# Placement, timing and PSUM columns of the second-layer alpha row transpose in the prologue

A Trainium2 kernel in raw Bass, reviewed for correctness before it was run.

## The reference

~~~python
import numpy as np
import jax
import jax.numpy as jnp
def _softmax(x, axis=-1):
    return jax.nn.softmax(x, axis=axis)
def _gelu(x):
    return jax.nn.gelu(x, approximate=True)
def _silu(x):
    return jax.nn.silu(x)
def _sigmoid(x):
    return jax.nn.sigmoid(x)
def _layernorm(x, axis=-1, eps=1e-05):
    m = jnp.mean(x, axis=axis, keepdims=True)
    v = jnp.var(x, axis=axis, keepdims=True)
    return (x - m) / jnp.sqrt(v + eps)
def _scatter_add(tgt, idx, src, axis=0):
    return tgt.at[idx].add(src)
def _segment_sum(src, seg, n):
    return jax.ops.segment_sum(src, seg, n)
kernel_name = 'mk_seq_postln_d1_jaxref_r4_cb6094'
def setup_inputs(seed: int=0):
    np.random.seed(seed)
    _w = jnp.asarray
    def _L0_attn_setup():
        import jax, jax.numpy as jnp
        import numpy as np
        B, T, D = (4, 1024, 256)
        def _rmsnorm(y, w):
            return y * jax.lax.rsqrt(jnp.mean(y * y, axis=-1, keepdims=True) + 1e-06) * w
        key = jax.random.key(seed)
        ks = jax.random.split(key, 6)
        std = np.sqrt(2.0 / D).astype(np.float32)
        return {'x': jax.random.normal(ks[0], (B, T, D), dtype=jnp.float32), 'Wr': jax.random.normal(ks[1], (D, D), dtype=jnp.float32) * std, 'Wk': jax.random.normal(ks[2], (D, D), dtype=jnp.float32) * std, 'Wv': jax.random.normal(ks[3], (D, D), dtype=jnp.float32) * std, 'Wo': jax.random.normal(ks[4], (D, D), dtype=jnp.float32) * std, 'decay': jnp.ones((D,), dtype=jnp.float32) * 0.99, 'ln_w': jnp.ones((D,), dtype=jnp.float32)}
    _L0_attn_in = _L0_attn_setup()
    def _L0_ffn_setup():
        import jax, jax.numpy as jnp
        import numpy as np
        def _binarize(w):
            alpha = jax.lax.stop_gradient(jnp.mean(jnp.abs(w), axis=1, keepdims=True))
            bw = alpha * jnp.sign(w)
            return w + jax.lax.stop_gradient(bw - w)
        key = jax.random.key(seed)
        k1, k2, k3, k4, k5 = jax.random.split(key, 5)
        D, H = (256, 1024)
        x = jax.random.normal(k1, (64, 196, D), dtype=jnp.float32)
        w1 = jax.random.normal(k2, (H, D), dtype=jnp.float32) * 0.02
        b1 = jax.random.normal(k3, (H,), dtype=jnp.float32) * 0.02
        w2 = jax.random.normal(k4, (D, H), dtype=jnp.float32) * 0.02
        b2 = jax.random.normal(k5, (D,), dtype=jnp.float32) * 0.02
        return {'x': x, 'w1': w1, 'b1': b1, 'w2': w2, 'b2': b2}
    _L0_ffn_in = _L0_ffn_setup()
    _d = {'L0_attn_x': _L0_attn_in['x'], 'L0_attn_Wr': _L0_attn_in['Wr'], 'L0_attn_Wk': _L0_attn_in['Wk'], 'L0_attn_Wv': _L0_attn_in['Wv'], 'L0_attn_Wo': _L0_attn_in['Wo'], 'L0_attn_decay': _L0_attn_in['decay'], 'L0_attn_ln_w': _L0_attn_in['ln_w'], 'L0_ffn_w1': _L0_ffn_in['w1'], 'L0_ffn_b1': _L0_ffn_in['b1'], 'L0_ffn_w2': _L0_ffn_in['w2'], 'L0_ffn_b2': _L0_ffn_in['b2']}
    _x0 = _d['L0_attn_x']
    _d['L0_attn_x'] = jax.random.normal(jax.random.fold_in(jax.random.key(seed), 1), (8, 2048, 256), dtype=_x0.dtype)
    del _x0
    return _d
def reference(L0_attn_x, L0_attn_Wr, L0_attn_Wk, L0_attn_Wv, L0_attn_Wo, L0_attn_decay, L0_attn_ln_w, L0_ffn_w1, L0_ffn_b1, L0_ffn_w2, L0_ffn_b2):
    def _L0_attn_ref(x, Wr, Wk, Wv, Wo, decay, ln_w):
        import jax, jax.numpy as jnp
        import numpy as np
        B, T, D = (4, 1024, 256)
        def _rmsnorm(y, w):
            return y * jax.lax.rsqrt(jnp.mean(y * y, axis=-1, keepdims=True) + 1e-06) * w
        Bsz, Tlen, Dm = x.shape
        r = jax.nn.sigmoid(jnp.einsum('btd,ed->bte', x, Wr))
        k = jnp.einsum('btd,ed->bte', x, Wk)
        v = jnp.einsum('btd,ed->bte', x, Wv)
        dec = jax.nn.sigmoid(decay)
        log_decay = jnp.log(jnp.clip(dec, 1e-07))
        t = jnp.arange(Tlen, dtype=x.dtype)[:, None]
        scale = jnp.exp(t * log_decay[None, :])
        kv = k * v
        cum = jnp.cumsum(kv / jnp.clip(scale, 1e-10)[None], axis=1)
        state = cum * scale[None]
        y = _rmsnorm(r * state, ln_w)
        return jnp.einsum('btd,ed->bte', y, Wo)
    def _L0_ffn_ref(x, w1, b1, w2, b2):
        import jax, jax.numpy as jnp
        import numpy as np
        def _binarize(w):
            alpha = jax.lax.stop_gradient(jnp.mean(jnp.abs(w), axis=1, keepdims=True))
            bw = alpha * jnp.sign(w)
            return w + jax.lax.stop_gradient(bw - w)
        bw1 = _binarize(w1)
        h = jnp.einsum('bsd,hd->bsh', x, bw1) + b1
        h = jax.nn.gelu(h, approximate=False)
        bw2 = _binarize(w2)
        out = jnp.einsum('bsh,dh->bsd', h, bw2) + b2
        return out
    x = L0_attn_x
    x = _layernorm(x + _L0_attn_ref(x, L0_attn_Wr, L0_attn_Wk, L0_attn_Wv, L0_attn_Wo, L0_attn_decay, L0_attn_ln_w), axis=-1)
    x = _layernorm(x + _L0_ffn_ref(x, L0_ffn_w1, L0_ffn_b1, L0_ffn_w2, L0_ffn_b2), axis=-1)
    return x
_drawn_inputs = setup_inputs
def setup_inputs(seed=0):
    import zlib
    import numpy as np
    out = dict(_drawn_inputs(seed))
    spreads = {'L0_attn_decay': (0.9900000095367432, 0.2), 'L0_attn_ln_w': (1.0, 0.2)}
    factors = {'L0_ffn_b1': 8.0, 'L0_ffn_b2': 2.923}
    for name, (base, spread) in spreads.items():
        noise = np.random.default_rng([zlib.crc32(name.encode()), seed]).standard_normal(out[name].shape)
        drawn = base * np.exp(spread * noise) if base else spread * noise
        out[name] = jnp.asarray(drawn.astype(out[name].dtype))
    for name, factor in factors.items():
        out[name] = (out[name] * factor).astype(out[name].dtype)
    return out
~~~

## The kernel before

This version passed the check below.

~~~python
import concourse.bass as bass
from concourse import mybir
from contextlib import ExitStack
P = 128
def postln_layer_kernel(nc, x, Wr, Wk, Wv, Wo, decay, ln_w, w1, b1, w2, b2, out):
    fp32, fp16, i32 = mybir.dt.float32, mybir.dt.float16, mybir.dt.int32
    ALU, ACT, AX = mybir.AluOpType, mybir.ActivationFunctionType, mybir.AxisListType
    RMAX = bass.bass_isa.ReduceOp.max
    B, T, D = x.shape
    H = w1.shape[0]
    CH = 512
    CPB = T // CH
    NCH = B * CPB
    TT = CH // P
    DC = D // P
    HC = H // P
    TOP = 16384.0
    X1S = 2048.0
    HTOP = 32768.0
    TINY = 1e-30
    EPS_RMS, EPS_LN = 1e-6, 1e-5
    CLIP_SCALE, LOG_CLIP = 1e-10, 23.025850929940457
    CLIP_DEC = 1e-7
    x_v = x.rearrange("b (c tt p) d -> (b c) p tt d", c=CPB, p=P)
    out_v = out.rearrange("b (c tt p) d -> (b c) p tt d", c=CPB, p=P)
    ctx = ExitStack()
    with ctx:
        def sb(name, shape, dt=fp32):
            return ctx.enter_context(nc.sbuf_tensor(name, shape, dt))
        def sem(name):
            return ctx.enter_context(nc.semaphore(name))
        ident = sb("ident", [P, P])
        ident16 = sb("ident16", [P, P], fp16)
        ones_col = sb("ones_col", [P, 1])
        ones_sq = sb("ones_sq", [P, P])
        proj_hi = sb("proj_hi", [P, 3, DC, D], fp16)
        proj_lo = sb("proj_lo", [P, 3, DC, D], fp16)
        woT = sb("woT", [P, DC, D])
        w1T = sb("w1T", [P, DC, H], fp16)
        w2T = sb("w2T", [P, HC, D], fp16)
        f1_scale = sb("f1_scale", [P, HC])
        b1c = sb("b1c", [P, HC])
        b2r = sb("b2r", [P, D])
        alpha2r = sb("alpha2r", [P, D])
        hid_scale = sb("hid_scale", [P, 1])
        decay_f = sb("decay_f", [P, DC, CH])
        clip_g = sb("clip_g", [P, DC, T])
        w_inv = sb("w_inv", [P, 3])
        proj_in = sb("proj_in", [P, 3, DC, D])
        wo_in = sb("wo_in", [P, DC, D])
        w1_in = sb("w1_in", [P, HC, D])
        w2_in = sb("w2_in", [P, DC, H])
        w1_sgn = sb("w1_sgn", [P, HC, D], fp16)
        w2_sgn = sb("w2_sgn", [P, DC, H], fp16)
        steps = sb("steps", [P, T])
        lnw_c = sb("lnw_c", [P, DC])
        dec_c = sb("dec_c", [P, 3, DC])
        log_clip = sb("log_clip", [P, 1])
        w_max = sb("w_max", [P, 4])
        w_amax = sb("w_amax", [P, 4])
        w_scl = sb("w_scl", [P, 4])
        alpha1 = sb("alpha1", [P, HC])
        alpha2 = sb("alpha2", [P, DC])
        hid_bound = sb("hid_bound", [P, 2, HC])
        alpha2_sq = sb("alpha2_sq", [P, DC, P])
        x_in = [sb(f"x_in{n}", [P, TT, D]) for n in range(CPB)]
        x_max = sb("x_max", [P, CPB, 2])
        x_scl = sb("x_scl", [P, CPB, 5])
        x_hi = sb("x_hi", [P, DC, CH], fp16)
        x_lo = sb("x_lo", [P, DC, CH], fp16)
        r_tanh = sb("r_tanh", [P, DC, CH])
        k_sb = sb("k_sb", [P, DC, CH])
        kv = sb("kv", [P, DC, CH])
        kvg = sb("kvg", [P, DC, CH])
        state = [sb(f"state{n}", [P, DC, CH]) for n in range(2)]
        y = sb("y", [P, DC, CH])
        y_sq = sb("y_sq", [P, DC, CH])
        y_sqs = sb("y_sqs", [P, CH])
        ms = sb("ms", [P, TT])
        rms = sb("rms", [P, TT])
        u = sb("u", [P, TT, D])
        u_st = sb("u_st", [P, TT, 6])
        u_mv = sb("u_mv", [P, TT, 2])
        u_ve = sb("u_ve", [P, TT])
        u_rstd = sb("u_rstd", [P, TT])
        x1 = sb("x1", [P, TT, D])
        x1b = [sb(f"x1b{n}", [P, TT, D]) for n in range(2)]
        x1_hi = sb("x1_hi", [P, DC, CH], fp16)
        x1_lo = sb("x1_lo", [P, DC, CH], fp16)
        hid = sb("hid", [P, HC, CH])
        hid_hi = sb("hid_hi", [P, HC, CH], fp16)
        hid_lo = sb("hid_lo", [P, HC, CH], fp16)
        z = [sb(f"z{n}", [P, TT, D]) for n in range(2)]
        z_st = sb("z_st", [P, TT, 6])
        z_mv = sb("z_mv", [P, TT, 2])
        z_ve = sb("z_ve", [P, TT])
        z_rstd = sb("z_rstd", [P, TT])
        z_out = [sb(f"z_out{n}", [P, TT, D]) for n in range(2)]
        neg_one = sb("neg_one", [P, 1])
        neg_half = sb("neg_half", [P, TT])
        abs_w1 = hid[:, 0:HC // 2, :].rearrange("p a (b d) -> p (a b) d", d=D)
        abs_w2 = hid[:, HC // 2:HC, :].rearrange("p (c a) t -> p c (a t)", c=DC)
        ps_o = ctx.enter_context(nc.psum_tensor("ps_o", [P, 2, CH], fp32))
        ps_f = ctx.enter_context(nc.psum_tensor("ps_f", [P, 2, CH], fp32))
        ps_r = ctx.enter_context(nc.psum_tensor("ps_r", [P, 3, CH], fp32))
        ps_s = ctx.enter_context(nc.psum_tensor("ps_s", [P, CH], fp32))
        f1_bank = [ps_f[:, 0, :], ps_f[:, 1, :], ps_r[:, 2, :]]
        NF = len(f1_bank)
        proj_bank = [ps_o[:, 0, :], ps_o[:, 1, :], ps_f[:, 0, :]]
        o_tok = ps_o[:, :, :].rearrange("p a (b d) -> p (a b) d", d=D)
        s_proj_in, s_wo_in, s_w1_in, s_w2_in = (sem(n) for n in ("proj_in_s", "wo_in_s", "w1_in_s", "w2_in_s"))
        s_small_in = sem("small_in_s")
        s_zeroed, s_ident, s_const = sem("zeroed_s"), sem("ident_s"), sem("const_s")
        s_wmax, s_wamax = sem("wmax_s"), sem("wamax_s")
        s_setup_pe, s_setup_ev, s_setup_v, s_setup_a = (sem(n) for n in ("setup_pe", "setup_ev", "setup_v", "setup_a"))
        s_sgn, s_wcopy, s_ready = sem("sgn_s"), sem("wcopy_s"), sem("weights_ready_s")
        s_winv, s_wscl, s_proj_hi, s_alpha, s_clip = sem("winv_s"), sem("wscl_s"), sem("proj_hi_s"), sem("alpha_s"), sem("clip_s")
        s_passed = [sem("passed_pool_s"), sem("passed_dve_s")]
        s_x_in = [sem(f"x_in_s{n}") for n in range(CPB)]
        s_xmax, s_xscl = sem("xmax_s"), sem("xscl_s")
        s_xamax = sem("xamax_s")
        s_xtmp = sem("xtmp_s")
        s_tx, s_xh, s_xl = sem("tx_s"), sem("xh_s"), sem("xl_s")
        s_proj, s_rk, s_kv, s_kvg = sem("proj_s"), sem("rk_s"), sem("kv_s"), sem("kvg_s")
        s_scan, s_y, s_ysq, s_ysqs = sem("scan_s"), sem("y_s"), sem("ysq_s"), sem("ysqs_s")
        s_o, s_ms, s_rms, s_u = sem("o_s"), sem("ms_s"), sem("rms_s"), sem("u_s")
        s_ust, s_umv, s_uve, s_urstd = sem("ust_s"), sem("umv_s"), sem("uve_s"), sem("urstd_s")
        s_x1, s_x1b, s_t1, s_x1h, s_x1l = sem("x1_s"), sem("x1b_s"), sem("t1_s"), sem("x1h_s"), sem("x1l_s")
        s_f1, s_gelu, s_hh, s_hl = sem("f1_s"), sem("gelu_s"), sem("hh_s"), sem("hl_s")
        s_f2, s_zmul, s_zadd = sem("f2_s"), sem("zmul_s"), sem("zadd_s")
        s_zst, s_zmv, s_zve, s_zrstd, s_zout = sem("zst_s"), sem("zmv_s"), sem("zve_s"), sem("zrstd_s"), sem("zout_s")
        s_stored = [sem(f"stored_s{n}") for n in range(2)]
        def stand_alone(eng):
            eng.sem_inc(s_passed[eng is nc.vector], 1)
        def steps_of(eng, prologue, step):
            prologue()
            with eng.Fori(0, B - 1) as b:
                for j in range(CPB):
                    step(b * CPB + j, b, j, NCH)
            for j in range(CPB):
                step((B - 1) * CPB + j, B - 1, j, CPB - j)
        def tile_groups(left):
            n = HC // 2 if left > 2 else 2
            return [slice(h, h + n) for h in range(0, HC, n)]
        block = ctx.enter_context(nc.Block())
        @block.sync
        def _(sp):
            def load(c, b, j):
                sp.dma_start(x_in[j][:, :, :], x_v[c]).then_inc(s_x_in[j], 16)
            for n in range(2):
                sp.sem_inc(s_stored[n], 16)
            load(0, 0, 0)
            for n, w in enumerate((Wr, Wk, Wv)):
                sp.dma_start(proj_in[:, n], w.rearrange("(c p) d -> p c d", p=P)).then_inc(s_proj_in, 16)
            load(1, 0, 1)
            sp.dma_start(wo_in[:, :, :], Wo.rearrange("(c p) d -> p c d", p=P)).then_inc(s_wo_in, 16)
            load(2, 0, 2)
            sp.dma_start(w1_in[:, :, :], w1.rearrange("(c p) d -> p c d", p=P)).then_inc(s_w1_in, 16)
            sp.dma_start(w2_in[:, :, :], w2.rearrange("(c p) h -> p c h", p=P)).then_inc(s_w2_in, 16)
            load(3, 0, 3)
            def step(i, b, j, left):
                if left > 4:
                    sp.wait_ge(s_u, TT * i + TT)
                    load(i + 4, b + 1, j)
                sp.wait_ge(s_zout, TT * i + TT)
                sp.dma_start(out_v[i], z_out[j % 2][:, :, :]).then_inc(s_stored[j % 2], 16)
            steps_of(sp, lambda: None, step)
            for n in range(2):
                sp.wait_ge(s_stored[n], 16 + 16 * NCH // 2)
        @block.tensor
        def _(pe):
            def transposes(dst, src, c):
                for dc in range(DC):
                    for tt in range(TT):
                        last = nc.tensor.transpose(dst[:, dc, tt * P:(tt + 1) * P],
                                                   src[:, tt, dc * P:(dc + 1) * P], ident[:, :])
                return last
            def TX(c, b, j, first=False):
                if not first:
                    pe.wait_ge(s_rk, 4 * c)
                pe.wait_ge(s_x_in[j], 16 * b + 16)
                transposes(ps_r, x_in[j], c).then_inc(s_tx, 1)
            def R(c, first, looped=True):
                pe.wait_ge(s_xh, c + 1)
                pe.wait_ge(s_xl, c + 1)
                for ec in range(DC):
                    for m in range(3):
                        if m < 2 and ec:
                            pe.wait_ge(s_rk, 4 * c + m + 1)
                        if m == 2 and (ec or not first):
                            pe.wait_ge(s_kv, 2 * c + ec)
                        if m == 2 and not ec and looped:
                            pe.wait_ge(s_gelu, HC * c - 2 * HC + 6)
                        if first and not ec:
                            pe.wait_ge(s_setup_ev, m + 1)
                        n = 0
                        for w, xx in ((proj_hi, x_hi), (proj_hi, x_lo), (proj_lo, x_hi)):
                            for dc in range(DC):
                                last = nc.tensor.matmul(ps_r[:, m, :], w[:, m, dc, ec * P:(ec + 1) * P],
                                                        xx[:, dc, :], start=(n == 0), stop=(n == 3 * DC - 1))
                                n += 1
                        last.then_inc(s_proj, 1)
            def O(c, k):
                pe.wait_ge(s_y, 2 * c + 2)
                if k >= 2:
                    pe.wait_ge(s_zmul, 2 * c - 2)
                elif k == 1:
                    pe.wait_ge(s_u, TT)
                for tt in range(TT):
                    for dc in range(DC):
                        nc.tensor.matmul(o_tok[:, tt, :], y[:, dc, tt * P:(tt + 1) * P], woT[:, dc, :],
                                         start=(dc == 0), stop=(dc == DC - 1))
                pe.wait_ge(s_ysqs, c + 1)
                if k:
                    pe.wait_ge(s_ms, c)
                for tt in range(TT):
                    last = nc.tensor.matmul(ps_s[:, tt:tt + 1], y_sqs[:, tt * P:(tt + 1) * P], ones_col[:, :],
                                            start=True, stop=True)
                last.then_inc(s_o, 1)
            def T1(c, first):
                pe.wait_ge(s_x1, TT * c + TT)
                if not first:
                    pe.wait_ge(s_gelu, HC * c)
                transposes(ps_f, x1, c).then_inc(s_t1, 1)
            def F1(c, left):
                pe.wait_ge(s_x1h, c + 1)
                pe.wait_ge(s_x1l, c + 1)
                for hc in range(HC):
                    if hc == NF - 1:
                        pe.wait_ge(s_kv, DC * c + DC * min(left, 2))
                    if hc >= NF:
                        pe.wait_ge(s_gelu, HC * c + hc - NF + 1)
                    for dc in range(DC):
                        for n, xx in enumerate((x1_hi, x1_lo)):
                            last = nc.tensor.matmul(f1_bank[hc % NF], w1T[:, dc, hc * P:(hc + 1) * P],
                                                    xx[:, dc, :], start=(dc == 0 and n == 0),
                                                    stop=(dc == DC - 1 and n == 1))
                    last.then_inc(s_f1, 1)
            def F2(c, left):
                if left > 1:
                    pe.wait_ge(s_u, TT * c + 2 * TT)
                for tt in range(TT):
                    for hc in range(HC):
                        if tt == 0:
                            pe.wait_ge(s_hl, HC * c + hc + 1)
                        for n, hh in enumerate((hid_hi, hid_lo)):
                            last = nc.tensor.matmul(o_tok[:, tt, :], hh[:, hc, tt * P:(tt + 1) * P],
                                                    w2T[:, hc, :], start=(hc == 0 and n == 0),
                                                    stop=(hc == HC - 1 and n == 1))
                    if tt % 2:
                        last.then_inc(s_f2, 1)
            pe.wait_ge(s_ident, 2)
            TX(0, 0, 0, True)
            pe.wait_ge(s_proj_in, 48)
            for n in range(3):
                for dc in range(DC):
                    for ec in range(DC):
                        last = nc.tensor.transpose(proj_bank[n][:, dc * D + ec * P:dc * D + (ec + 1) * P],
                                                   proj_in[:, n, ec, dc * P:(dc + 1) * P], ident[:, :])
                last.then_inc(s_setup_pe, 1)
            def other_weights():
                pe.wait_ge(s_wo_in, 16)
                for dc in range(DC):
                    for ec in range(DC):
                        last = nc.tensor.transpose(ps_s[:, dc * D + ec * P:dc * D + (ec + 1) * P],
                                                   wo_in[:, ec, dc * P:(dc + 1) * P], ident[:, :])
                last.then_inc(s_setup_pe, 1)
                pe.wait_ge(s_sgn, 1)
                for dc in range(DC):
                    bank = ps_f[:, dc, :].bitcast(fp16)
                    for hc in range(HC):
                        last = nc.tensor.transpose(bank[:, hc * P:(hc + 1) * P],
                                                   w1_sgn[:, hc, dc * P:(dc + 1) * P], ident16[:, :])
                last.then_inc(s_setup_pe, 1)
            def w2_transposes():
                pe.wait_ge(s_sgn, 2)
                pe.wait_ge(s_wcopy, 2)
                for half in range(2):
                    bank = ps_f[:, half, :].bitcast(fp16)
                    for h4 in range(HC // 2):
                        for dc in range(DC):
                            hc = half * (HC // 2) + h4
                            last = nc.tensor.transpose(bank[:, h4 * D + dc * P:h4 * D + (dc + 1) * P],
                                                       w2_sgn[:, dc, hc * P:(hc + 1) * P], ident16[:, :])
                last.then_inc(s_setup_pe, 1)
            def alpha_row():
                pe.wait_ge(s_setup_v, 3)
                pe.wait_ge(s_ms, 2)
                for dc in range(DC):
                    last = nc.tensor.matmul(ps_s[:, dc * P:(dc + 1) * P], alpha2_sq[:, dc, :], ident[:, :],
                                            start=True, stop=True)
                last.then_inc(s_setup_pe, 1)
            def prologue():
                R(0, True, looped=False)
                TX(1, 0, 1)
                other_weights()
                pe.wait_ge(s_setup_v, 2)
                O(0, 0)
                w2_transposes()
                R(1, False, looped=False)
                TX(2, 0, 2)
                pe.wait_ge(s_wcopy, 4)
                T1(0, True)
                O(1, 1)
                F1(0, NCH)
                alpha_row()
            def step(i, b, j, left):
                if left > 2:
                    R(i + 2, False)
                F2(i, left)
                if left > 1:
                    T1(i + 1, False)
                if left > 3:
                    TX(i + 3, b + (j + 3) // CPB, (j + 3) % CPB)
                if left > 2:
                    O(i + 2, 2)
                if left > 1:
                    F1(i + 1, left - 1)
            steps_of(pe, prologue, step)
        @block.scalar
        def _(act):
            def xh(c, j):
                act.wait_ge(s_tx, c + 1)
                act.wait_ge(s_xscl, c + 1)
                nc.scalar.activation(x_hi[:, :, :], ps_r[:, 0:DC, :], ACT.Copy,
                                     scale=x_scl[:, j, 0:1]).then_inc(s_xh, 1)
            def rk(c, j, ecs=range(DC)):
                for ec in ecs:
                    act.wait_ge(s_proj, 6 * c + 3 * ec + 1)
                    nc.scalar.activation(r_tanh[:, ec, :], ps_r[:, 0, :], ACT.Tanh,
                                         scale=x_scl[:, j, 2:3]).then_inc(s_rk, 1)
                    act.wait_ge(s_proj, 6 * c + 3 * ec + 2)
                    nc.scalar.activation(k_sb[:, ec, :], ps_r[:, 1, :], ACT.Copy,
                                         scale=x_scl[:, j, 3:4]).then_inc(s_rk, 1)
            def ysq(c):
                for ec in range(DC):
                    act.wait_ge(s_y, 2 * c + ec + 1)
                    nc.scalar.activation(y_sq[:, ec, :], y[:, ec, :], ACT.Square).then_inc(s_ysq, 1)
            def x1h(c):
                act.wait_ge(s_t1, c + 1)
                nc.scalar.activation(x1_hi[:, :, :], ps_f[:, :, :], ACT.Copy, scale=X1S).then_inc(s_x1h, 1)
            def gelu(c):
                for hc in range(HC):
                    act.wait_ge(s_f1, HC * c + hc + 1)
                    nc.scalar.activation(hid[:, hc, :], f1_bank[hc % NF], ACT.Gelu,
                                         bias=b1c[:, hc:hc + 1],
                                         scale=f1_scale[:, hc:hc + 1]).then_inc(s_gelu, 1)
            def hh(c, part):
                act.wait_ge(s_gelu, HC * c + part.stop)
                nc.scalar.activation(hid_hi[:, part, :], hid[:, part, :], ACT.Copy,
                                     scale=hid_scale[:, :]).then_inc(s_hh, part.stop - part.start)
            act.dma_start(lnw_c[:, :], ln_w.rearrange("(c p) -> p c", p=P),
                          allow_slow_non_contiguous=True).then_inc(s_small_in, 16)
            act.dma_start(dec_c[:, 0, :], decay.rearrange("(c p) -> p c", p=P),
                          allow_slow_non_contiguous=True).then_inc(s_small_in, 16)
            act.dma_start(b1c[:, :], b1.rearrange("(c p) -> p c", p=P),
                          allow_slow_non_contiguous=True).then_inc(s_small_in, 16)
            act.dma_start(b2r[:, :], b2.rearrange("(a d) -> a d", a=1).to_broadcast([P, D])).then_inc(s_small_in, 16)
            act.wait_ge(s_small_in, 64)
            nc.scalar.activation(dec_c[:, 1, :], dec_c[:, 0, :], ACT.Sigmoid).then_inc(s_setup_a, 1)
            act.wait_ge(s_setup_v, 1)
            nc.scalar.activation(dec_c[:, 2, :], dec_c[:, 1, :], ACT.Ln).then_inc(s_setup_a, 1)
            for n in range(3):
                act.wait_ge(s_setup_pe, n + 1)
                act.wait_ge(s_wscl, 1)
                nc.scalar.activation(proj_hi[:, n].rearrange("p c e -> p (c e)"), proj_bank[n], ACT.Copy,
                                     scale=w_scl[:, n:n + 1]).then_inc(s_proj_hi, 1)
            def clip_table():
                act.wait_ge(s_setup_a, 2)
                act.wait_ge(s_const, 1)
                for dc in range(DC):
                    nc.scalar.activation(clip_g[:, dc, :], steps[:, :], ACT.Exp, bias=log_clip[:, :],
                                         scale=dec_c[:, 2, dc:dc + 1]).then_inc(s_setup_a, 1)
            def alphas1():
                act.wait_ge(s_w1_in, 16)
                for hc in range(HC):
                    nc.scalar.activation(abs_w1[:, hc, :], w1_in[:, hc, :], ACT.Abs,
                                         accum_out=alpha1[:, hc:hc + 1]).then_inc(s_alpha, 1)
            def alphas2():
                act.wait_ge(s_w2_in, 16)
                for dc in range(DC):
                    nc.scalar.activation(abs_w2[:, dc, :], w2_in[:, dc, :], ACT.Abs,
                                         accum_out=alpha2[:, dc:dc + 1]).then_inc(s_alpha, 1)
            def w1_copies():
                act.wait_ge(s_setup_pe, 5)
                for dc in range(DC):
                    nc.scalar.activation(w1T[:, dc, :], ps_f[:, dc, :].bitcast(fp16), ACT.Copy).then_inc(s_wcopy, 1)
            def w2_copies():
                act.wait_ge(s_setup_pe, 6)
                for half in range(2):
                    dst = w2T[:, half * 4:half * 4 + 4, :].rearrange("p a d -> p (a d)")
                    nc.scalar.activation(dst, ps_f[:, half, :].bitcast(fp16), ACT.Copy).then_inc(s_wcopy, 1)
            def prologue():
                xh(0, 0)
                clip_table()
                rk(0, 0)
                xh(1, 1)
                alphas1()
                w1_copies()
                ysq(0)
                alphas2()
                w2_copies()
                rk(1, 1)
                xh(2, 2)
                x1h(0)
                act.wait_ge(s_ready, 1)
                ysq(1)
                gelu(0)
                act.wait_ge(s_ready, 2)
            def step(i, b, j, left):
                parts = tile_groups(left)
                for part in parts[:-1]:
                    hh(i, part)
                if left > 2:
                    rk(i + 2, (j + 2) % CPB, (0,))
                hh(i, parts[-1])
                if left > 2:
                    rk(i + 2, (j + 2) % CPB, (1,))
                    ysq(i + 2)
                if left > 1:
                    x1h(i + 1)
                if left > 3:
                    xh(i + 3, (j + 3) % CPB)
                if left > 1:
                    gelu(i + 1)
            steps_of(act, prologue, step)
        @block.vector
        def _(dve):
            def xmax(c, b, j):
                dve.wait_ge(s_x_in[j], 16 * b + 16)
                nc.vector.tensor_reduce(x_max[:, j, 0:1], x_in[j][:, :, :], AX.XY, ALU.max,
                                        apply_absolute_value=True).then_inc(s_xmax, 1)
            def xl(c, j):
                dve.wait_ge(s_xh, c + 1)
                nc.vector.scalar_tensor_tensor(out=x_lo[:, :, :], in0=ps_r[:, 0:DC, :], scalar=x_scl[:, j, 0:1],
                                               in1=x_hi[:, :, :], op0=ALU.mult,
                                               op1=ALU.subtract).then_inc(s_xl, 1)
            def kvs(c, j, ec):
                dve.wait_ge(s_proj, 6 * c + 3 * ec + 3)
                dve.wait_ge(s_rk, 4 * c + 2 * ec + 2)
                nc.vector.scalar_tensor_tensor(out=kv[:, ec, :], in0=ps_r[:, 2, :], scalar=x_scl[:, j, 4:5],
                                               in1=k_sb[:, ec, :], op0=ALU.mult,
                                               op1=ALU.mult).then_inc(s_kv, 1)
            def scans(c, j, ec):
                dve.wait_ge(s_kvg, 2 * c + ec + 1)
                first = state[(j + 1) % 2][:, ec, CH - 1:CH] if j % CPB else 0.0
                nc.vector.tensor_tensor_scan(state[j % 2][:, ec, :], decay_f[:, ec, :], kvg[:, ec, :], first,
                                             ALU.mult, ALU.add).then_inc(s_scan, 1)
                dve.wait_ge(s_scan, 2 * c + ec + 1)
                nc.vector.scalar_tensor_tensor(out=y[:, ec, :], in0=r_tanh[:, ec, :], scalar=1.0,
                                               in1=state[j % 2][:, ec, :], op0=ALU.add,
                                               op1=ALU.mult).then_inc(s_y, 1)
            def mean_sq(c):
                dve.wait_ge(s_o, c + 1)
                nc.vector.tensor_scalar(ms[:, :], ps_s[:, 0:TT], 1.0 / D, 4.0 * EPS_RMS, ALU.mult,
                                        ALU.add).then_inc(s_ms, 1)
            def residual1(c, j):
                dve.wait_ge(s_rms, c + 1)
                for tt in range(TT):
                    nc.vector.scalar_tensor_tensor(out=u[:, tt, :], in0=o_tok[:, tt, :], scalar=rms[:, tt:tt + 1],
                                                   in1=x_in[j][:, tt, :], op0=ALU.mult,
                                                   op1=ALU.add).then_inc(s_u, 1)
                for tt in range(TT):
                    dve.wait_ge(s_u, TT * c + tt + 1)
                    nc.vector.bn_stats(u_st[:, tt, :], u[:, tt, :]).then_inc(s_ust, 1)
                dve.wait_ge(s_ust, TT * c + TT)
                stand_alone(dve)
                for tt in range(TT):
                    nc.vector.bn_aggr(u_mv[:, tt, :], u_st[:, tt, :]).then_inc(s_umv, 1)
            def norm1(c):
                dve.wait_ge(s_urstd, c + 1)
                for tt in range(TT):
                    nc.vector.tensor_scalar(x1[:, tt, :], u[:, tt, :], u_mv[:, tt, 0:1], u_rstd[:, tt:tt + 1],
                                            ALU.subtract, ALU.mult).then_inc(s_x1, 1)
            def x1l(c):
                dve.wait_ge(s_x1h, c + 1)
                nc.vector.scalar_tensor_tensor(out=x1_lo[:, :, :], in0=ps_f[:, :, :], scalar=X1S,
                                               in1=x1_hi[:, :, :], op0=ALU.mult,
                                               op1=ALU.subtract).then_inc(s_x1l, 1)
            def hl(c, part):
                dve.wait_ge(s_hh, HC * c + part.stop)
                nc.vector.scalar_tensor_tensor(out=hid_lo[:, part, :], in0=hid[:, part, :], scalar=hid_scale[:, :],
                                               in1=hid_hi[:, part, :], op0=ALU.mult,
                                               op1=ALU.subtract).then_inc(s_hl, part.stop - part.start)
            def zmul(c, j):
                for half in range(2):
                    dve.wait_ge(s_f2, 2 * c + half + 1)
                    nc.vector.tensor_tensor(z[j % 2][:, 2 * half:2 * half + 2, :], o_tok[:, 2 * half:2 * half + 2, :],
                                            alpha2r[:, :].unsqueeze(1).to_broadcast([P, 2, D]),
                                            ALU.mult).then_inc(s_zmul, 1)
            def zstats(c, j):
                for tt in range(TT):
                    dve.wait_ge(s_zadd, 2 * c + tt // 2 + 1)
                    nc.vector.bn_stats(z_st[:, tt, :], z[j % 2][:, tt, :]).then_inc(s_zst, 1)
                dve.wait_ge(s_zst, TT * c + TT)
                stand_alone(dve)
                for tt in range(TT):
                    nc.vector.bn_aggr(z_mv[:, tt, :], z_st[:, tt, :]).then_inc(s_zmv, 1)
            def norm2(c, b, j):
                dve.wait_ge(s_zrstd, c + 1)
                dve.wait_ge(s_stored[j % 2], 16 * (2 * b + j // 2) + 16)
                for tt in range(TT):
                    nc.vector.tensor_scalar(z_out[j % 2][:, tt, :], z[j % 2][:, tt, :], z_mv[:, tt, 0:1],
                                            z_rstd[:, tt:tt + 1], ALU.subtract, ALU.mult).then_inc(s_zout, 1)
            chain = sem("dve_setup_chain")
            done = [0]
            def link(ins):
                done[0] += 1
                ins.then_inc(chain, 1)
                dve.wait_ge(chain, done[0])
            xmax(0, 0, 0)
            dve.wait_ge(s_proj_in, 48)
            for n in range(3):
                nc.vector.tensor_reduce(w_max[:, n:n + 1], proj_in[:, n], AX.XY, ALU.max,
                                        apply_absolute_value=True).then_inc(s_wmax, 1)
            dve.wait_ge(s_setup_a, 1)
            dve.wait_ge(s_small_in, 64)
            nc.vector.tensor_scalar_max(dec_c[:, 1, :], dec_c[:, 1, :], CLIP_DEC).then_inc(s_setup_v, 1)
            dve.wait_ge(s_wamax, 1)
            link(nc.vector.tensor_scalar_max(w_max[:, 0:3], w_amax[:, 0:3], TINY))
            link(nc.vector.reciprocal(w_scl[:, 0:3], w_max[:, 0:3]))
            nc.vector.tensor_scalar_mul(w_scl[:, 0:3], w_scl[:, 0:3], TOP).then_inc(s_wscl, 1)
            nc.vector.tensor_scalar_mul(w_inv[:, 0:1], w_max[:, 0:1], 0.5 / TOP)
            nc.vector.tensor_scalar_mul(w_inv[:, 1:3], w_max[:, 1:3], 1.0 / TOP).then_inc(s_winv, 1)
            for n in range(3):
                dve.wait_ge(s_proj_hi, n + 1)
                nc.vector.scalar_tensor_tensor(out=proj_lo[:, n].rearrange("p c e -> p (c e)"), in0=proj_bank[n],
                                               scalar=w_scl[:, n:n + 1],
                                               in1=proj_hi[:, n].rearrange("p c e -> p (c e)"), op0=ALU.mult,
                                               op1=ALU.subtract).then_inc(s_setup_ev, 1)
                if n == 0:
                    xl(0, 0)
            def decay_rows():
                dve.wait_ge(s_const, 1)
                for dc in range(DC):
                    nc.vector.tensor_scalar(decay_f[:, dc, :], steps[:, 0:CH], 0.0, dec_c[:, 1, dc:dc + 1],
                                            ALU.mult, ALU.add)
            def wo():
                dve.wait_ge(s_setup_pe, 4)
                for dc in range(DC):
                    last = nc.vector.tensor_scalar(woT[:, dc, :], ps_s[:, dc * D:(dc + 1) * D], lnw_c[:, dc:dc + 1],
                                                   None, ALU.mult)
                last.then_inc(s_setup_v, 1)
            def sign(src, dst, landed):
                dve.wait_ge(landed, 16)
                link(nc.vector.tensor_scalar(dst[:, :, :], src[:, :, :], 0.0, None, ALU.is_lt))
                nc.vector.scalar_tensor_tensor(out=dst[:, :, :], in0=src[:, :, :], scalar=0.0, in1=dst[:, :, :],
                                               op0=ALU.is_gt, op1=ALU.subtract).then_inc(s_sgn, 1)
            def hidden_bound():
                dve.wait_ge(s_alpha, HC + DC)
                link(nc.vector.scalar_tensor_tensor(out=hid_bound[:, 0, :], in0=b1c[:, :], scalar=-1.0,
                                                    in1=b1c[:, :], op0=ALU.mult, op1=ALU.max))
                link(nc.vector.tensor_tensor(hid_bound[:, 1, :], hid_bound[:, 0, :], alpha1[:, :], ALU.add))
                nc.vector.tensor_reduce(w_max[:, 3:4], hid_bound[:, 1, :], AX.X, ALU.max).then_inc(s_wmax, 1)
                nc.vector.tensor_scalar_mul(f1_scale[:, :], alpha1[:, :], 1.0 / (D * X1S)).then_inc(s_ready, 1)
            def hidden_scale():
                dve.wait_ge(s_wamax, 2)
                link(nc.vector.tensor_scalar_max(w_max[:, 3:4], w_amax[:, 3:4], TINY))
                link(nc.vector.reciprocal(w_scl[:, 3:4], w_max[:, 3:4]))
                nc.vector.tensor_scalar_mul(hid_scale[:, :], w_scl[:, 3:4], HTOP).then_inc(s_ready, 1)
                link(nc.vector.tensor_scalar(alpha2[:, :], alpha2[:, :], w_max[:, 3:4], 1.0 / (H * HTOP), ALU.mult,
                                             ALU.mult))
                for dc in range(DC):
                    last = nc.vector.tensor_scalar(alpha2_sq[:, dc, :], ones_sq[:, :], alpha2[:, dc:dc + 1], None,
                                                   ALU.mult)
                last.then_inc(s_setup_v, 1)
            def alpha_rows():
                dve.wait_ge(s_setup_pe, 7)
                nc.vector.tensor_copy(alpha2r[:, :], ps_s[:, 0:D]).then_inc(s_alpha, 1)
                dve.wait_ge(s_alpha, HC + DC + 1)
            def prologue():
                decay_rows()
                xmax(1, 0, 1)
                for dc in range(DC):
                    dve.wait_ge(s_setup_a, 3 + dc)
                    nc.vector.tensor_scalar_min(clip_g[:, dc, :], clip_g[:, dc, :], 1.0).then_inc(s_clip, 1)
                kvs(0, 0, 0)
                sign(w1_in, w1_sgn, s_w1_in)
                kvs(0, 0, 1)
                wo()
                scans(0, 0, 0)
                scans(0, 0, 1)
                xl(1, 1)
                sign(w2_in, w2_sgn, s_w2_in)
                mean_sq(0)
                xmax(2, 0, 2)
                residual1(0, 0)
                kvs(1, 1, 0)
                hidden_bound()
                norm1(0)
                scans(1, 1, 0)
                kvs(1, 1, 1)
                x1l(0)
                scans(1, 1, 1)
                hidden_scale()
                xmax(3, 0, 3)
                xl(2, 2)
                mean_sq(1)
                alpha_rows()
            def step(i, b, j, left):
                if left > 1:
                    residual1(i + 1, (j + 1) % CPB)
                if left > 4:
                    xmax(i + 4, b + 1, j)
                parts = tile_groups(left)
                for part in parts[:-1]:
                    hl(i, part)
                if left > 2:
                    kvs(i + 2, (j + 2) % CPB, 0)
                hl(i, parts[-1])
                if left > 1:
                    norm1(i + 1)
                if left > 2:
                    scans(i + 2, (j + 2) % CPB, 0)
                    kvs(i + 2, (j + 2) % CPB, 1)
                    scans(i + 2, (j + 2) % CPB, 1)
                zmul(i, j)
                if left > 1:
                    x1l(i + 1)
                zstats(i, j)
                if left > 3:
                    xl(i + 3, (j + 3) % CPB)
                if left > 2:
                    mean_sq(i + 2)
                norm2(i, b, j)
            steps_of(dve, prologue, step)
        @block.gpsimd
        def _(pool):
            def scales(c, j):
                pool.wait_ge(s_xmax, c + 1)
                stand_alone(pool)
                nc.gpsimd.partition_all_reduce(x_max[:, j, 1:2], x_max[:, j, 0:1], P, RMAX).then_inc(s_xamax, 1)
                pool.wait_ge(s_xamax, c + 1)
                stand_alone(pool)
                nc.gpsimd.tensor_scalar(x_scl[:, j, 1:2], x_max[:, j, 1:2], TINY, 1.0 / TOP, ALU.max,
                                        ALU.mult).then_inc(s_xtmp, 1)
                pool.wait_ge(s_xtmp, c + 1)
                nc.gpsimd.tensor_tensor(x_scl[:, j, 0:1], x_scl[:, j, 1:2], neg_one[:, :], ALU.pow)
                nc.gpsimd.tensor_tensor(x_scl[:, j, 2:5], w_inv[:, :],
                                        x_scl[:, j, 1:2].to_broadcast([P, 3]), ALU.mult).then_inc(s_xscl, 1)
            def gate(c, j, ecs=range(DC)):
                for ec in ecs:
                    pool.wait_ge(s_kv, 2 * c + ec + 1)
                    nc.gpsimd.tensor_tensor(kvg[:, ec, :], kv[:, ec, :], clip_g[:, ec, j * CH:(j + 1) * CH],
                                            ALU.mult).then_inc(s_kvg, 1)
            def ysqs(c):
                pool.wait_ge(s_ysq, 2 * c + 2)
                nc.gpsimd.tensor_tensor(y_sqs[:, :], y_sq[:, 0, :], y_sq[:, 1, :], ALU.add).then_inc(s_ysqs, 1)
            def root_rms(c):
                pool.wait_ge(s_ms, c + 1)
                nc.gpsimd.tensor_tensor(rms[:, :], ms[:, :], neg_half[:, :], ALU.pow).then_inc(s_rms, 1)
            def root_u(c):
                pool.wait_ge(s_umv, TT * c + TT)
                stand_alone(pool)
                nc.gpsimd.tensor_scalar(u_ve[:, :], u_mv[:, :, 1], EPS_LN, 1.0, ALU.add, ALU.mult).then_inc(s_uve, 1)
                pool.wait_ge(s_uve, c + 1)
                nc.gpsimd.tensor_tensor(u_rstd[:, :], u_ve[:, :], neg_half[:, :], ALU.pow).then_inc(s_urstd, 1)
            def add_b2(c, j):
                pool.wait_ge(s_x1, TT * c + TT)
                nc.gpsimd.tensor_tensor(x1b[j % 2][:, :, :], x1[:, :, :],
                                        b2r[:, :].unsqueeze(1).to_broadcast([P, TT, D]),
                                        ALU.add).then_inc(s_x1b, 1)
            def zadd(c, j):
                pool.wait_ge(s_x1b, c + 1)
                for half in range(2):
                    pool.wait_ge(s_zmul, 2 * c + half + 1)
                    part = z[j % 2][:, 2 * half:2 * half + 2, :]
                    nc.gpsimd.tensor_tensor(part, part, x1b[j % 2][:, 2 * half:2 * half + 2, :],
                                            ALU.add).then_inc(s_zadd, 1)
            def root_z(c):
                pool.wait_ge(s_zmv, TT * c + TT)
                stand_alone(pool)
                nc.gpsimd.tensor_scalar(z_ve[:, :], z_mv[:, :, 1], EPS_LN, 1.0, ALU.add, ALU.mult).then_inc(s_zve, 1)
                pool.wait_ge(s_zve, c + 1)
                nc.gpsimd.tensor_tensor(z_rstd[:, :], z_ve[:, :], neg_half[:, :], ALU.pow).then_inc(s_zrstd, 1)
            nc.gpsimd.memset(ident[:, :], 0.0).then_inc(s_zeroed, 1)
            nc.gpsimd.memset(ident16[:, :], 0.0).then_inc(s_zeroed, 1)
            nc.gpsimd.memset(ones_col[:, :], 1.0)
            nc.gpsimd.memset(ones_sq[:, :], 1.0)
            nc.gpsimd.memset(neg_half[:, :], -0.5)
            nc.gpsimd.memset(neg_one[:, :], -1.0)
            pool.wait_ge(s_zeroed, 2)
            for m in (ident, ident16):
                nc.gpsimd.affine_select(out=m[:, :], in_=m[:, :], compare_op=ALU.not_equal, fill=1.0, base=0,
                                        pattern=[[-1, P]], channel_multiplier=1).then_inc(s_ident, 1)
            nc.gpsimd.memset(log_clip[:, :], LOG_CLIP)
            nc.gpsimd.iota(steps[:, :], [[1, T]], base=0, channel_multiplier=0,
                           allow_small_or_imprecise_dtypes=True).then_inc(s_const, 1)
            pool.wait_ge(s_wmax, 3)
            nc.gpsimd.partition_all_reduce(w_amax[:, 0:3], w_max[:, 0:3], P, RMAX).then_inc(s_wamax, 1)
            def prologue():
                pool.wait_ge(s_winv, 1)
                scales(0, 0)
                scales(1, 1)
                pool.wait_ge(s_clip, DC)
                gate(0, 0)
                ysqs(0)
                scales(2, 2)
                root_rms(0)
                root_u(0)
                gate(1, 1, (0,))
                pool.wait_ge(s_wmax, 4)
                nc.gpsimd.partition_all_reduce(w_amax[:, 3:4], w_max[:, 3:4], P, RMAX).then_inc(s_wamax, 1)
                gate(1, 1, (1,))
                ysqs(1)
                scales(3, 3)
                add_b2(0, 0)
                root_rms(1)
            def step(i, b, j, left):
                if left > 1:
                    root_u(i + 1)
                if left > 2:
                    gate(i + 2, (j + 2) % CPB, (0,))
                if left > 1:
                    add_b2(i + 1, j + 1)
                if left > 2:
                    gate(i + 2, (j + 2) % CPB, (1,))
                    ysqs(i + 2)
                zadd(i, j)
                if left > 4:
                    scales(i + 4, j)
                root_z(i)
                if left > 2:
                    root_rms(i + 2)
            steps_of(pool, prologue, step)
_INS = ['L0_attn_x', 'L0_attn_Wr', 'L0_attn_Wk', 'L0_attn_Wv', 'L0_attn_Wo', 'L0_attn_decay', 'L0_attn_ln_w',
        'L0_ffn_w1', 'L0_ffn_b1', 'L0_ffn_w2', 'L0_ffn_b2']
_OUTS = [((8, 2048, 256), 'float32')]
def kernel(**inputs):
    import numpy as _np
    import concourse.bacc as _bacc
    from concourse import mybir as _mybir
    from concourse.bass_utils import run_bass_kernel_spmd as _run
    nc = _bacc.Bacc("TRN2", target_bir_lowering=False, num_devices=1)
    arrays, args = {}, []
    for name in _INS:
        a = _np.ascontiguousarray(inputs[name])
        arrays[f"in_{name}_dram"] = a
        args.append(nc.dram_tensor(f"in_{name}_dram", a.shape, _mybir.dt.from_np(a.dtype), kind="ExternalInput").ap())
    for i, (shape, dtype) in enumerate(_OUTS):
        dt = _mybir.dt.from_np(_np.dtype(dtype))
        args.append(nc.dram_tensor(f"out_{i}_dram", shape, dt, kind="ExternalOutput").ap())
    postln_layer_kernel(nc, *args)
    r = _run(nc, [arrays], core_ids=[0])
    got = tuple(r.results[0][f"out_{i}_dram"] for i in range(len(_OUTS)))
    return got[0]
~~~

## The change

The prologue builds `alpha2r`, the per-output-channel scale of the second feed-forward matrix broadcast over all partitions, by multiplying `alpha2_sq` with the identity into `ps_s` and copying the result out on the Vector engine. The change gives this product the upper half of `ps_s`, columns 256 to 511, so that it no longer shares columns with the mean-square sums in `ps_s[:, 0:TT]`. With separate columns the Tensor engine need not wait for `s_ms`, and `alpha_row()` moves ahead of `F1(0, NCH)`. The row is then ready early, and the Tensor engine has one wait fewer before the main loop.

~~~diff
--- before.py
+++ after.py
@@ -284,11 +284,10 @@
                                                        w2_sgn[:, dc, hc * P:(hc + 1) * P], ident16[:, :])
                 last.then_inc(s_setup_pe, 1)
             def alpha_row():
                 pe.wait_ge(s_setup_v, 3)
-                pe.wait_ge(s_ms, 2)
-                for dc in range(DC):
-                    last = nc.tensor.matmul(ps_s[:, dc * P:(dc + 1) * P], alpha2_sq[:, dc, :], ident[:, :],
+                for dc in range(DC):
+                    last = nc.tensor.matmul(ps_s[:, D + dc * P:D + (dc + 1) * P], alpha2_sq[:, dc, :], ident[:, :],
                                             start=True, stop=True)
                 last.then_inc(s_setup_pe, 1)
             def prologue():
                 R(0, True, looped=False)
@@ -301,10 +300,10 @@
                 TX(2, 0, 2)
                 pe.wait_ge(s_wcopy, 4)
                 T1(0, True)
                 O(1, 1)
+                alpha_row()
                 F1(0, NCH)
-                alpha_row()
             def step(i, b, j, left):
                 if left > 2:
                     R(i + 2, False)
                 F2(i, left)
@@ -565,9 +564,9 @@
                                                    ALU.mult)
                 last.then_inc(s_setup_v, 1)
             def alpha_rows():
                 dve.wait_ge(s_setup_pe, 7)
-                nc.vector.tensor_copy(alpha2r[:, :], ps_s[:, 0:D]).then_inc(s_alpha, 1)
+                nc.vector.tensor_copy(alpha2r[:, :], ps_s[:, D:2 * D]).then_inc(s_alpha, 1)
                 dve.wait_ge(s_alpha, HC + DC + 1)
             def prologue():
                 decay_rows()
                 xmax(1, 0, 1)
~~~

## The check

The check is the build for the chip, then a run in the instruction-level simulator with its race detector on. The run must end, and the outputs must be finite and agree with the reference within bounds. The ways it can end:

A. it passes
B. a data race: two accesses to the same memory (SBUF, PSUM or DRAM) that nothing orders, a PSUM bank conflict among them
C. a semaphore race: a wait that different increments can meet, or an increment or clear that is not ordered with a wait and can change what the wait sees
D. deadlock or hang: instructions wait on each other for ever, whether the build finds the cycle, the simulator stops, or the run times out
E. NaN or inf turns up in an output or on the way
F. wrong values: finite, but they differ from the reference by more than the check allows
G. a read of memory that was never written or still holds another tile's data, or an access out of bounds
H. the build refuses the kernel: no space, an operand or instruction that the hardware rules do not allow, or a check of the builder such as low-precision accumulation
I. the chip stops the program with an error

## The review, before the run

**ps_s, the bank that changes hands.** `ps_s` is `[P, CH]` fp32, 512 × 4 = 2048 bytes per partition, which is exactly one PSUM bank. Columns 0:4 (mean squares) and 256:512 (alpha row) are different bytes of the same bank, on all 128 partitions.

The prologue accesses, in order:
- PE `O(1, 1)` writes `ps_s[:, 0:4]`. Its last matmul raises `s_o` to 2.
- DVE `mean_sq(1)` waits `s_o >= 2` and reads `ps_s[:, 0:TT]`. It then raises `s_ms` to 2.
- PE `alpha_row()` now follows `O(1, 1)` directly and writes `ps_s[:, D:2*D]`. Its only wait is `pe.wait_ge(s_setup_v, 3)`.

The third increment of `s_setup_v` comes from `hidden_scale()`. In the DVE prologue that precedes `xmax(3, 0, 3)`, `xl(2, 2)` and `mean_sq(1)`, so the wait says nothing about `mean_sq(1)`. The deleted `pe.wait_ge(s_ms, 2)` was the only edge from that read to these writes. In the other direction, `s_o >= 2` is raised before `alpha_row()` starts, so it does not order the read after the alpha matmuls either. The PE write and the DVE read of one bank are unordered.

The Trainium skill's page "PSUM — Partial Sum Buffer" says that different engines collide per bank and 32-partition quadrant, even at disjoint columns. Its rule is to guard by bank, not by address.

**Can they overlap in time?** After `scans(1, 1, 1)` gives `s_y = 4`, PE runs eight 256-column fp32 matmuls, waits for `s_ysqs`, and then issues the four one-column sums. Meanwhile DVE runs the small `hidden_scale` operations and two 1024-element passes. `s_setup_v = 3` is probably reached by the time `O(1, 1)` ends. `s_o = 2` then releases DVE at about the moment PE enters `alpha_row()`. Overlap is plausible, and no line prevents it.

**Rest of the kernel.** It keeps whole-bank discipline. `s_f2` is raised per two tiles, which is one bank of `o_tok`. `F1` waits `s_gelu` per bank, and `O` waits `s_ms` before reusing `ps_s`. Nothing in the passing version shows that unordered accesses to one bank are tolerated.

**Checked and safe:**
- Deadlock: `F1(0)` now waits behind `hidden_scale()`. That needs `s_wamax >= 2`, `s_wmax >= 4`, `s_alpha >= HC + DC`, `x1l(0)` and `scans(1, 1, 1)`. None of these needs `F1(0)` or `gelu(0)`. `O(1, 1)` already needed `s_y = 4`.
- Counts: `s_setup_pe` still ends at 7 (3 + 1 + 1 + 1 + 1). ACT waits for at most 6, and `alpha_rows()` waits for 7. Moving the increment before `F1(0)` adds no second incrementer.
- Alpha read: `dve.wait_ge(s_setup_pe, 7)` precedes the copy from `ps_s[:, D:2 * D]`. Writer and reader columns agree, and D + 2 × 128 = 512 fits the bank.
- Reuse in the loop: `O(2, 2)` waits `s_y >= 6` and `s_ms >= 2`. The scans for chunk 2 come after the alpha copy, whose completion DVE waits for through `s_alpha`.
- Earlier use: `wo()` reads `ps_s` before `s_setup_v = 2`, which PE waits for. `mean_sq(0)` is covered by `s_ms >= 1` in `O(1, 1)`.
- Written bits: `start=True` on the alpha matmuls clears the bank's bits but not its data. Every group in `ps_s` is a single start-and-stop matmul, so no partial sum is lost.
- `alpha2_sq`, `ident` and `ones_sq` are ordered as before. Numerics are unchanged.

**Least trust:** `alpha_row()` against `mean_sq(1)` in the single bank `ps_s`. Separate columns remove the byte overlap but not the bank overlap. The change passes only if the race detector compares byte ranges alone.

Chances: A 11%, B 83%, C 1%, D 2%, E 0.5%, F 1%, G 0.5%, H 0.5%, I 0.5%.

Forecast: B.

## The result

The version failed with a data race.

~~~text
PsumBankConflict: PSUM bank conflict (core 0): DVE READ(ps_s) and the earlier PE WRITE(ps_s) both use PSUM bank 7, partitions 0-31, and nothing orders them: the earlier instruction is PE instruction #178 and engine DVE is only synchronized with PE instructions through #176. Two engines may not access one 2048-byte PSUM bank within the same 32-partition quadrant at the same time, reads included and whether or not their bytes overlap (here partitions 0-127 on PE and 0-127 on DVE): the bank is one single-ported RAM per partition and the hardware does not arbitrate. On trn2 the NEFF runs to completion and NRT reports TRAINIUM_NC_ERROR_TYPE_PSUM_COLLISION (NRT_EXEC_COMPLETED_WITH_ERR, code 1004), a colliding read can return corrupted data and a colliding Activation or DVE write is mostly dropped; measured for every pairing of a PE write, an Activation read or write and a DVE read or write in one block, clean across quadrants and across banks. Order the two with a semaphore wait, or put them on different banks. (neuron-cc's scheduler fences such pairs, in a pass concourse does not run; Tile serializes the accesses to each PSUM bank.)
Prior Instruction I-375 :  PE Matmult out=[dt.float32@ps_s_set+384:[[512, 128], [1, 128]]] in=[dt.float32@ident_set:[[128, 128], [1, 128]], dt.float32@alpha2_sq_set+128:[[256, 128], [1, 128]]] start_tensor_calc=True stop_tensor_calc=True tile_size=(128, 128) tile_position=(0, 0)  update:S[setup_pe]++1
Current Instruction I-2607 : DVE TensorScalarPtr wait:S[o_s]>=2 out=[dt.float32@ms_set:[[4, 128], [1, 4]]] in=[dt.float32@ps_s_set:[[512, 128], [1, 4]], 0.00390625, 0.000004] op0=AluOpType.mult reverse0=False op1=AluOpType.add reverse1=False apply_transpose=False is_tensor_scalar_addr=False is_scalar_tensor_tensor=False is_tensor_tensor_scan=False negate_second_output=False  update:S[ms_s]++1
~~~

## The repair

A later version passed the same check. Against the failing version:

~~~diff
--- before.py
+++ after.py
@@ -222,12 +222,14 @@
                 if not first:
                     pe.wait_ge(s_gelu, HC * c)
                 transposes(ps_f, x1, c).then_inc(s_t1, 1)
-            def F1(c, left):
+            def F1(c, left, first=False):
                 pe.wait_ge(s_x1h, c + 1)
                 pe.wait_ge(s_x1l, c + 1)
                 for hc in range(HC):
                     if hc == NF - 1:
                         pe.wait_ge(s_kv, DC * c + DC * min(left, 2))
+                        if first:
+                            pe.wait_ge(s_alpha, HC + DC + 1)
                     if hc >= NF:
                         pe.wait_ge(s_gelu, HC * c + hc - NF + 1)
                     for dc in range(DC):
@@ -285,8 +287,9 @@
                 last.then_inc(s_setup_pe, 1)
             def alpha_row():
                 pe.wait_ge(s_setup_v, 3)
-                for dc in range(DC):
-                    last = nc.tensor.matmul(ps_s[:, D + dc * P:D + (dc + 1) * P], alpha2_sq[:, dc, :], ident[:, :],
+                pe.wait_ge(s_kv, 2 * DC)
+                for dc in range(DC):
+                    last = nc.tensor.matmul(ps_r[:, 2, dc * P:(dc + 1) * P], alpha2_sq[:, dc, :], ident[:, :],
                                             start=True, stop=True)
                 last.then_inc(s_setup_pe, 1)
             def prologue():
@@ -302,7 +305,7 @@
                 T1(0, True)
                 O(1, 1)
                 alpha_row()
-                F1(0, NCH)
+                F1(0, NCH, first=True)
             def step(i, b, j, left):
                 if left > 2:
                     R(i + 2, False)
@@ -565,7 +568,7 @@
                 last.then_inc(s_setup_v, 1)
             def alpha_rows():
                 dve.wait_ge(s_setup_pe, 7)
-                nc.vector.tensor_copy(alpha2r[:, :], ps_s[:, D:2 * D]).then_inc(s_alpha, 1)
+                nc.vector.tensor_copy(alpha2r[:, :], ps_r[:, 2, 0:D]).then_inc(s_alpha, 1)
                 dve.wait_ge(s_alpha, HC + DC + 1)
             def prologue():
                 decay_rows()
~~~

## Which parts matter

Each of these was run through the same check:

- only the part of the repair at lines 288 to 289 (from `for dc in range(DC):`) of the failing version: gave wrong values ("output 0 (8, 2048, 256): relative error 1.414e+00 (under 2e-2 is asked for); farthest at (0, 855, 73): -8.571930885314941 for 3.7068021297454834")
- the repair without its part at lines 231 to 231 (from `if hc >= NF:`) of the failing version: failed with a data race ("PsumBankConflict: PSUM bank conflict (core 0): DVE READ(ps_r) and the earlier PE WRITE(ps_r) both use PSUM bank 6, partitions 0-31, and nothing orders them: the earlier instruction is PE instruction #190 and engine DVE is only synchronized with PE instructions through #178. Two engines may not access one 2048-byte PSUM bank within the same 32-partition quadrant at the same time, reads included and whether or not their bytes overlap (here partitions 0-127 on PE and 0-127 on DVE): the bank is one single-ported RAM per partition and the hardware does not ar")
- the repair without its part at lines 305 to 305 (from `F1(0, NCH)`) of the failing version: failed with a data race ("PsumBankConflict: PSUM bank conflict (core 0): DVE READ(ps_r) and the earlier PE WRITE(ps_r) both use PSUM bank 6, partitions 0-31, and nothing orders them: the earlier instruction is PE instruction #190 and engine DVE is only synchronized with PE instructions through #178. Two engines may not access one 2048-byte PSUM bank within the same 32-partition quadrant at the same time, reads included and whether or not their bytes overlap (here partitions 0-127 on PE and 0-127 on DVE): the bank is one single-ported RAM per partition and the hardware does not ar")
- the repair without its part at lines 568 to 568 (from `nc.vector.tensor_copy(alpha2r[:, :], ps_s[:, D:2 * D]).then_inc(s_alph`) of the failing version: gave wrong values ("output 0 (8, 2048, 256): relative error 1.414e+00 (under 2e-2 is asked for); farthest at (0, 855, 73): -8.571930885314941 for 3.7068021297454834")
- only the part of the repair at lines 225 to 225 (from `def F1(c, left):`) of the failing version: failed with a data race, as before
- only the part of the repair at lines 568 to 568 (from `nc.vector.tensor_copy(alpha2r[:, :], ps_s[:, D:2 * D]).then_inc(s_alph`) of the failing version: failed with a data race, as before

## Why

**The fault.** `ps_s` is `[P, CH]` fp32, or 512 × 4 = 2048 bytes per partition, which is one whole PSUM bank. The change split it by columns: mean-square sums in 0:4, alpha row in 256:512. It also deleted `pe.wait_ge(s_ms, 2)` from `alpha_row()`. Separate columns are still the same bank on all 128 partitions.

**Order of events.**
- PE issues `O(1, 1)`, whose last matmul raises `s_o` to 2.
- PE goes straight into `alpha_row()`, which waits only for `s_setup_v >= 3`. That value is raised in `hidden_scale()`, which DVE runs before `mean_sq(1)`.
- DVE runs `mean_sq(1)`, released by `s_o >= 2`.

Neither wait orders the alpha matmuls against that read. The tool's numbers fit. DVE is synchronized through PE #176, the last matmul of `O(1, 1)`. The two alpha matmuls (DC = 2) are then #177 and #178. The message names #178, output offset `ps_s_set+384`, which is D + 1 × 128. The current instruction is the `ms` operation with `wait:S[o_s]>=2`. The bank is 7: `ps_o` takes 0–1, `ps_f` 2–3, `ps_r` 4–6, `ps_s` 7.

**What in the repair removes it.** The matmul line that now writes `ps_r[:, 2, dc * P:(dc + 1) * P]` takes the alpha row out of bank 7. Run alone, the part that holds this line gave no race report and failed on values instead, with relative error 1.414. So that part ends the conflict. DVE was then still copying `ps_s[:, D:2 * D]`, which by the code holds the Wo transposes left by `other_weights()`.

**What the new place requires.**
- The copy at 568 must read `ps_r[:, 2, 0:D]`. The repair without it gave the same 1.414.
- `ps_r[:, 2, :]` is also `f1_bank[2]`, so `F1(0)` overwrites it at `hc == 2`. `pe.wait_ge(s_alpha, HC + DC + 1)` holds PE until the copy is done.
- Without that wait, or without `first=True` at the call, the check reports a new conflict on bank 6 between PE #190 and a DVE read synchronized through #178. Four matmuls per `hc` from #179 put `hc == 2` at #187–190, so #190 is its last.

The `F1` lines therefore have nothing to do with the original conflict; they pay for the bank chosen. Alone, the new signature at 225 and the copy at 568 each left the original race in place.

**Cure or silence.** It is a cure. The two accesses are on different banks, and the new bank is ordered on both sides.

**Not settled.** `pe.wait_ge(s_kv, 2 * DC)` was not run apart from the matmul line. By the code it looks redundant: `O(1, 1)` waits `s_y >= 4`, the fourth `s_y` follows `s_kvg >= 4`, and Pool raises that only after `s_kv >= 4`.

Putting `pe.wait_ge(s_ms, 2)` back at the head of `alpha_row()` should also order the pair in bank 7, at the price of holding `F1(0)` behind `mean_sq(1)` (not run). Moving `alpha_row()` back after `F1(0, NCH)` without that wait would still leave the pair unordered by any line (not run).

## On a chip

Yes, where the two accesses overlap in time: by the Trainium skill's page "PSUM — Partial Sum Buffer", a matmul write and a Vector read in one bank and quadrant raise `PSUM_COLLISION` (status 1004) even at disjoint columns, and the read can return wrong data, here the `ms` of chunk 1. No chip run is shown, so how often the accesses would meet there is not known.

## The review in hindsight

The review was right, in both the letter and the pair of accesses. Two steps decided it. The first was sizing `ps_s` as 2048 bytes and so as one bank, which made the separate columns irrelevant. The second was placing the third increment of `s_setup_v` in `hidden_scale()`, ahead of `mean_sq(1)` in the DVE prologue, so that the remaining wait could not stand in for the deleted `pe.wait_ge(s_ms, 2)`. It also checked the opposite direction: "`s_o >= 2` is raised before `alpha_row()` starts". The tool's #176 and #178 show exactly that gap.

The paragraph on whether the two overlap in time was not needed for the forecast. The checker reported that nothing orders the pair, and the run does not settle the actual timing. The other places listed as safe brought no failure in any run shown.

## What to carry to other kernels

When a change moves a buffer to other columns of a PSUM tensor and drops a wait for it, work out the bank in bytes: disjoint columns of one 2048-byte bank, in the same 32-partition quadrant, still need a semaphore between two engines. For each remaining wait, find the increment that meets it and check that it comes after the other engine's access, not merely near it. When the cure is another bank, list that bank's next writer and last reader too: here leaving out the wait before `F1` reused `ps_r[:, 2, :]` gave the same error on bank 6.
